# A change to a kernel

A Trainium2 kernel in raw Bass. Each change is traced through the code before it is run; then its result is given, and at the end why.

## The inputs

From the reference program:

~~~python
kernel_name = 'mk_seq_preln_d1_jaxref_r8_be47e3'
~~~

The reference program's inputs, by name, type and shape:

~~~text
L0_attn_x: float32 [2, 1024, 128]
L0_attn_Wq: float32 [128, 128]
L0_attn_bq: float32 [128]
L0_attn_Wk: float32 [128, 128]
L0_attn_bk: float32 [128]
L0_attn_Wv: float32 [128, 128]
L0_attn_bv: float32 [128]
L0_attn_Wo: float32 [128, 128]
L0_attn_bo: float32 [128]
L0_ffn_Wq: float32 [128, 128]
L0_ffn_bq: float32 [128]
L0_ffn_Wk: float32 [128, 128]
L0_ffn_bk: float32 [128]
L0_ffn_Wv: float32 [128, 128]
L0_ffn_bv: float32 [128]
L0_ffn_Wp: float32 [128, 128]
L0_ffn_bp: float32 [128]
L0_ffn_Wr: float32 [15, 128]
L0_ffn_br: float32 [15]
L0_ffn_Ws: float32 [2, 128]
L0_ffn_bs: float32 [2]
L0_ffn_temperature: float32 [16, 1, 1]
L0_ffn_query_embedding: float32 [16, 1, 8]
~~~

## The kernel

This version passes the check below. Parts that the changes do not touch are left out, as marked.

~~~python
import concourse.bass as bass
from concourse import mybir
from contextlib import ExitStack
F32 = mybir.dt.float32
BF16 = mybir.dt.bfloat16
ALU = mybir.AluOpType
ACT = mybir.ActivationFunctionType
AX = mybir.AxisListType
B, S, D, H = 2, 1024, 128, 16
DH = D // H
TILES = S // 128
HALF = 512
PAIRS = H // 2
SEGMENTS = 2 * B
ALL_PAIRS = SEGMENTS * PAIRS
NG = H - 1
TOP = 3
EPS = 1e-5
COMBOS = 6
CROWS = COMBOS * DH
MROWS = 3 * DH
MAIN_PARTS = {"q": (0, 0, 1), "k": (1, 0, 0)}
VROW = DH + 1
VPAIR = 2 * TILES * VROW
TURN_STEP = 5
AHEAD = 4
FIRST_AHEAD = 2
FIRST_STEPS = {0: (2, 1, 1, 1, 1, 1, 1, 1), 1: (1, 1, 1, 1, 1, 1, 2, 1)}
W_COLS = {}
_at = 0
for _name, _n in (("q1", D), ("k1", D), ("v1", D), ("o1", D), ("q2", D), ("k2", D), ("v2", D),
                  ("p2", D + NG + 2), ("ident", D), ("heads", H), ("sums", 4)):
    W_COLS[_name] = (_at, _at + _n)
    _at += _n
W_WIDTH = _at
COLS = ["bq1", "bk1", "bq2", "bk2", "qe", "temp"]
R_COLS = {}
_at = 0
for _name, _n in (("bv1", D), ("bo1", D), ("bv2", D), ("bp", D), ("brs", NG + 2)):
    R_COLS[_name] = (_at, _at + _n)
    _at += _n
R_WIDTH = _at
OUTW = D + NG + 2
LAST = D - 2 * DH
EXTRA = {}
def _plan():
    def put(at, kind, g, n):
        EXTRA[at] = (kind, g, n)
    for at, kind, n in (((1, 0), "t", 0), ((1, 1), "t", 1), ((1, 2), "q", 0), ((1, 5), "q", 1),
                        ((1, 7), "k", 0), ((2, 1), "k", 1), ((2, 3), "v", 0), ((2, 5), "v", 1)):
        put(at, kind, 1, n)
    for b in range(B):
        p = PAIRS * (b + 1) + 1
        for s, kind, n in ((1, "y", 0), (2, "y", 1), (6, "t", 0), (7, "t", 1), (8, "q", 0), (9, "q", 1),
                           (10, "n", 0), (11, "k", 0), (14, "k", 1), (15, "v", 0), (16, "v", 1),
                           (18, "r", 0), (22, "r", 1)):
            put((p + s // TILES, s % TILES), kind, b if kind == "y" else B + b, n)
    for n, s in enumerate((5, 6, 7)):
        put((ALL_PAIRS - 2, s), "z", 0, n)
_plan()
SUMS_STEP, SUMS_AT = 6, [PAIRS, 2 * PAIRS, 3 * PAIRS]
def later(p, s, steps):
    return (p + (s + steps) // TILES, (s + steps) % TILES)
def at_step(work, p, s):
    return work.get((p, s), []) if isinstance(p, int) else []
def extra_at(p, s):
    return [EXTRA[p, s]] if isinstance(p, int) and (p, s) in EXTRA else []
def extras_before(p, s=0):
    return sum(at < (p, s) for at in EXTRA)
def due(p, s):
    if not isinstance(p, int) or p not in FIRST_STEPS:
        return [(1 + (s + AHEAD) // TILES, (s + AHEAD) % TILES)]
    done = FIRST_AHEAD + sum(sum(FIRST_STEPS[q]) - TILES for q in range(p)) + sum(FIRST_STEPS[p][:s])
    return [(1 + i // TILES, i % TILES) for i in range(done, done + FIRST_STEPS[p][s])]
def moe_attention_program(nc, x, wmat, wcol, wrow, out, qc, kc, os_, rs_):
    ctx = ExitStack()
    with ctx:
        def sb(name, shape, dt=F32):
            return ctx.enter_context(nc.sbuf_tensor(name, shape, dt))
        def sem(name):
            return ctx.enter_context(nc.semaphore(name))
        X = sb("X", [128, B, TILES, D])
        W = sb("W", [128, W_WIDTH])
        C = sb("C", [128, len(COLS)])
        R = sb("R", [128, R_WIDTH])
# ... lines 86 to 98 left out
        XN = sb("XN", [128, TILES, D])
        XNT = sb("XNT", [128, S])
        QT = sb("QT", [128, S])
        QR = sb("QR", [128, S])
        KR = sb("KR", [128, S])
        QB = sb("QB", [128, 3, S], BF16)
        KB = sb("KB", [128, 3, S], BF16)
        SQ = sb("SQ", [128, S])
        N2 = sb("N2", [128, TILES * H])
        RN = sb("RN", [128, TILES * H])
        RH = sb("RH", [128, S])
        VA = sb("VA", [128, ALL_PAIRS, VPAIR])
        STQ = sb("STQ", [128, 2, 2, S], BF16)
        STK = sb("STK", [128, 2, S], BF16)
        MXQ = sb("MXQ", [128, 2, 2, S], BF16)
        MXK = sb("MXK", [128, 2, S], BF16)
        VR = sb("VR", [128, 2, VPAIR])
        NM = sb("NM", [128, 2, 2 * TILES])
        NB = sb("NB", [2 * TILES, 2, 2, 128], BF16)
        PT = sb("PT", [128, 2, 4, HALF])
        E = sb("E", [128, 2, HALF])
        ON = sb("ON", [128, S])
        DEN = sb("DEN", [128, S])
        DC = sb("DC", [128, 128])
        RC = sb("RC", [128, 128])
        RDEN = sb("RDEN", [128, S])
        WL = sb("WL", [128, 2, 2 * OUTW + 2])
        RS = sb("RS", [128, TILES, 2])
        ONN = sb("ONN", [128, S])
        Z = sb("Z", [128, TILES, OUTW])
        GL = sb("GL", [128, TILES, NG + 2])
        GE = sb("GE", [128, TILES, NG + 2])
        GM = sb("GM", [128, 2, TILES])
        T8 = sb("T8", [128, TILES, 8])
        GS = sb("GS", [128, 2, TILES])
        GR = sb("GR", [128, 2, TILES])
        G3 = sb("G3", [128, 3, TILES])
        SW = sb("SW", [128, TILES, 2])
        gate = sb("gate", [128, TILES])
        ST = ctx.enter_context(nc.psum_tensor("ST", [128, 2, HALF], F32))
        MX = ctx.enter_context(nc.psum_tensor("MX", [128, 2, 2 * HALF], F32))
        PV = ctx.enter_context(nc.psum_tensor("PV", [128, HALF], F32))
        XB = ctx.enter_context(nc.psum_tensor("XB", [128, HALF], F32))
        last_bank = [XB[:, :], MX[:, 0, 0:HALF], MX[:, 0, HALF:]]
        pair_bank = [ST[:, 0, :], ST[:, 1, :], MX[:, 1, 0:HALF], MX[:, 1, HALF:], PV[:, :], *last_bank]
        wide_bank = [ST[:, 0, :], ST[:, 1, :], MX[:, 0, 0:HALF], MX[:, 0, HALF:]]
        first_bank = {("t", 0): ST[:, 0, :], ("t", 1): ST[:, 1, :], ("q", 0): MX[:, 0, 0:HALF],
                      ("q", 1): MX[:, 0, HALF:], ("k", 0): MX[:, 1, 0:HALF], ("k", 1): MX[:, 1, HALF:],
                      ("v", 0): XB[:, :], ("v", 1): PV[:, :]}
        FIRST = [("t", 0), ("t", 1), ("q", 0), ("k", 0), ("q", 1), ("k", 1), ("v", 0), ("v", 1)]
        x_loaded = [sem(f"x_loaded{b}") for b in range(B)]
        w_loaded = sem("w_loaded")
        ones_ready = sem("ones_ready")
        fill_ready = sem("fill_ready")
        ld_queries = sem("ld_queries")
        ld_first = sem("ld_first")
        scaled = sem("scaled")
        pv_zero = sem("pv_zero")
        small_act = sem("small_act")
        small_ready = sem("small_ready")
        ld_mx = [sem(f"ld_mx{u}") for u in range(2)]
        ld_st = [sem(f"ld_st{u}") for u in range(2)]
        ld_m = [sem(f"ld_m{u}") for u in range(2)]
        st_ready, exp_done = sem("st_ready"), sem("exp_done")
        mx_ready, mx_taken = sem("mx_ready"), sem("mx_taken")
        nm_first, nm_ready = sem("nm_first"), sem("nm_ready")
        pv_done, evac = sem("pv_done"), sem("evac")
        e_store = [sem(f"e_store{u}") for u in range(2)]
        first_full = sem("first_full")
        xb_full = sem("xb_full")
        stats_dve, var_ready, ln_pool = sem("stats_dve"), sem("var_ready"), sem("ln_pool")
        xn_first, xn_ready = sem("xn_first"), sem("xn_ready")
        xnt_ready = sem("xnt_ready")
        q_first, q_rest, q_second = sem("q_first"), sem("q_rest"), sem("q_second")
        k_first, k_rest, k_second = sem("k_first"), sem("k_rest"), sem("k_second")
        v_ready, sq_act, n_act = sem("v_ready"), sem("sq_act"), sem("n_act")
        rn_ready, q_normed = sem("rn_ready"), sem("q_normed")
        q_third, k_third, q_pool = sem("q_third"), sem("k_third"), sem("q_pool")
        first_main, first_rest = sem("first_main"), sem("first_rest")
        main_stored, rest_stored = sem("main_stored"), sem("rest_stored")
        on_loaded, dc_loaded, dc_ready, rc_stored, r_loaded = (sem("on_loaded"), sem("dc_loaded"),
                                                               sem("dc_ready"), sem("rc_stored"), sem("r_loaded"))
        on_ready = sem("on_ready")
        wl_zero, wl_sums, wl_loaded = sem("wl_zero"), sem("wl_sums"), sem("wl_loaded")
        last_loaded = [sem(f"last_loaded{half}") for half in range(2)]
        last_inverse, last_ready = sem("last_inverse"), sem("last_ready")
        pair_ready, rs_ready, pair_added = sem("pair_ready"), sem("rs_ready"), sem("pair_added")
        biased, y_taken = sem("biased"), sem("y_taken")
        z_ready, z_taken = sem("z_ready"), sem("z_taken")
        g_dve, g_act, out_ready, out_stored = sem("g_dve"), sem("g_act"), sem("out_ready"), sem("out_stored")
        ITERATIONS = ALL_PAIRS // 2
        SPANS = [(0, 1), (1, 2), (2, 4), (4, 5), (5, 6), (6, 8), (8, 9), (9, 10), (10, 12), (12, 13), (13, 15), (15, 16)]
        def xb_use(p, s):
            return p + 1 + extras_before(p, s) + (s >= TURN_STEP)
        G_STEPS, G_BEFORE = 18, 5
        block = ctx.enter_context(nc.Block())
        def wait(eng, s, value):
            if not isinstance(value, int) or value > 0:
                eng.wait_ge(s, value)
        def wide(p, s):
            return isinstance(p, int) and (p, s) >= (ALL_PAIRS - 2, TURN_STEP)
        def score_bank(p, s, j):
            return wide_bank[j] if wide(p, s) else ST[:, j % 2, :]
        def load_first(eng, kind, part):
            for c in range(3):
                for hh in range(2):
                    if MAIN_PARTS[kind][c] == part:
                        rows = slice(64 * hh + DH * c, 64 * hh + DH * (c + 1))
                        head = slice(DH * hh, DH * (hh + 1))
                        to, source = ((MXQ[rows, 0, hh, :], QB[head, part, :]) if kind == "q" else
                                      (MXK[rows, 0, :], KB[head, 2 - part, :]))
                        eng.dma_start(to, source).then_inc(ld_queries if (kind, part) == ("q", 0) else ld_first, 16)
        def store_main(eng, g, q=True):
            for c, part in enumerate(MAIN_PARTS["q" if q else "k"]):
                eng.dma_start((qc if q else kc)[c, D * g:D * (g + 1), :], QB[:, part, :] if q else KB[:, 2 - part, :])\
                   .then_inc(main_stored if g else first_main, 16)
        def store_rest(eng, g, q=True):
            scratch, B3 = (qc, QB) if q else (kc, KB)
            eng.dma_start(scratch[3:6, D * g:D * (g + 1), :].rearrange("c p t -> p c t"), B3[:, :, :])\
               .then_inc(rest_stored if g else first_rest, 16)
        MAIN, REST = 6 * 16, 2 * 16
        @block.sync
        def _(sp):
            for b in range(B):
                sp.dma_start(X[:, b], x[b * S:(b + 1) * S].rearrange("(t p) c -> p t c", p=128))\
                  .then_inc(x_loaded[b], 16)
                if b == 0:
                    sp.dma_start(W[:, :], wmat).then_inc(w_loaded, 16)
                    sp.dma_start(C[:, :], wcol).then_inc(w_loaded, 16)
                    sp.dma_start(R[:, :], wrow.to_broadcast([128, R_WIDTH])).then_inc(w_loaded, 16)
            def load_max(p, u):
                for hh in range(2):
                    rows = slice(64 * hh, 64 * hh + MROWS)
                    sp.dma_start(MXQ[rows, u, hh, :], qc[0:3, bass.ds(DH * (2 * p + hh), DH), :]).then_inc(ld_mx[u], 16)
                    sp.dma_start(MXK[rows, u, :], kc[0:3, bass.ds(DH * (2 * p + hh), DH), :]).then_inc(ld_mx[u], 16)
            def load_scores(p, u):
                for hh in range(2):
                    sp.dma_start(STQ[64 * hh:64 * hh + CROWS, u, hh, :], qc[:, bass.ds(DH * (2 * p + hh), DH), :])\
                      .then_inc(ld_st[u], 16)
                    sp.dma_start(STK[64 * hh:64 * hh + CROWS, u, :], kc[:, bass.ds(DH * (2 * p + hh), DH), :])\
                      .then_inc(ld_st[u], 16)
                sp.dma_start(VR[:, u, :], VA[:, bass.ds(p, 1), :]).then_inc(ld_st[u], 16)
            def load_shift(u):
                for hh in range(2):
                    for part in range(2):
                        r = 64 * hh + CROWS + part
                        sp.dma_start(STQ[r:r + 1, u, hh, :], NB[TILES * hh:TILES * (hh + 1), u, part, :])\
                          .then_inc(ld_m[u], 16)
            def store_result(p, u):
                for hh in range(2):
                    for qh in range(2):
                        g = 2 * hh + qh
                        sp.dma_start(os_[bass.ds(2 * p + hh, 1), qh], E[32 * g:32 * g + VROW, u, :])\
                          .then_inc(e_store[u], 16)
            def pair(p, u, first=False, left=3):
                if left >= 1:
                    if not first:
                        sp.wait_ge(pv_done, TILES * p)
                    load_scores(p + 1, 1 - u)
                if not first:
                    sp.wait_ge(evac, p)
                    store_result(p - 1, 1 - u)
                if left >= 3:
                    sp.wait_ge(mx_ready, 2 * TILES * (p + 2))
                    load_max(p + 3, 1 - u)
                if left >= 1:
                    sp.wait_ge(nm_ready, p + 2)
                    load_shift(1 - u)
            sp.wait_ge(fill_ready, 2)
            for kind, part, there in (("k", 0, k_first), ("q", 1, q_second), ("k", 1, k_second)):
                sp.wait_ge(there, 2)
                load_first(sp, kind, part)
            store_main(sp, 0)
            store_main(sp, 0, q=False)
            sp.wait_ge(first_main, MAIN)
            load_max(1, 1)
            sp.wait_ge(fill_ready, 4)
            sp.wait_ge(q_third, 1)
            store_rest(sp, 0)
            sp.wait_ge(k_third, 1)
            store_rest(sp, 0, q=False)
            sp.wait_ge(first_rest, REST)
            sp.wait_ge(v_ready, 2)
            load_scores(0, 0)
            sp.wait_ge(nm_ready, 1)
            load_shift(0)
            sp.wait_ge(mx_ready, 2 * TILES)
            load_max(2, 0)
            pair(0, 0, first=True)
            with sp.Fori(0, 2) as k:
                pair(2 * k + 1, 1)
                pair(2 * k + 2, 0)
            for g in range(SEGMENTS - 1):
                sp.wait_ge(main_stored, MAIN * (g + 1))
                sp.wait_ge(rest_stored, REST * (g + 1))
# ... lines 294 to 305 left out
                pair(p, p % 2, left=left)
            sp.wait_ge(on_ready, SEGMENTS - 1)
            for u in range(2):
                sp.wait_ge(e_store[u], 64 * (ALL_PAIRS // 2 - u))
            heads = slice(H * (SEGMENTS - 1), H * SEGMENTS - 2)
            for qh in range(2):
                here = slice(qh * HALF, (qh + 1) * HALF)
                sp.dma_start(DEN[0:LAST, here], os_[heads, qh, DH:VROW, :].to_broadcast([H - 2, DH, HALF]))\
                  .then_inc(last_loaded[qh], 16)
                sp.dma_start(ON[0:LAST, here], os_[heads, qh, 0:DH, :]).then_inc(last_loaded[qh], 16)
            for b in range(B):
                for n in range(2):
                    sp.wait_ge(out_ready, 2 * b + n + 1)
                    at = b * S + n * HALF
                    sp.dma_start(out[at:at + HALF].rearrange("(t p) c -> p t c", p=128), X[:, b, 4 * n:4 * n + 4])\
                      .then_inc(out_stored, 16)
            sp.wait_ge(out_stored, 16 * 2 * B)
            sp.wait_ge(rc_stored, 16 * 3)
        @block.tensor
        def _(pe):
            def maxima(pm, u, qt, it):
                if qt == 0 and isinstance(pm, int) and pm == 0:
                    pe.wait_ge(ld_queries, 4 * 16)
                    pe.wait_ge(ld_first, 8 * 16)
                elif qt == 0:
                    pe.wait_ge(ld_mx[u], 64 * (it + u))
                for hh in range(2):
                    wait(pe, mx_taken, 2 * TILES * pm + 2 * qt + hh - 1)
                    for kh in range(2):
                        here = slice(kh * HALF, (kh + 1) * HALF)
                        last = nc.tensor.matmul(MX[:, hh, here], MXQ[:, u, hh, qt * 128:(qt + 1) * 128],
                                                MXK[:, u, here], start=True, stop=True)
                    last.then_inc(mx_ready, 1)
            bank_use = [None]
            def wait_bank(turned):
                if bank_use[0] is None:
                    wait(pe, nm_ready, turned)
                    return
                kind, g, n = bank_use[0]
                if kind == "q" and g >= B:
                    pe.wait_ge(q_first, 2 * g + n + 1)
                elif kind == "n":
                    pe.wait_ge(n_act, g - B + 1)
                elif kind == "r":
                    pe.wait_ge(q_normed, 2 * (g - B) + n + 1)
                else:
                    reader = {"t": xnt_ready, "q": q_rest, "k": k_rest, "v": v_ready, "y": y_taken, "z": z_taken}
                    pe.wait_ge(reader[kind], 2 * g + n + 1)
                bank_use[0] = None
            def turn_maxima(pm, u):
                pe.wait_ge(mx_taken, 2 * TILES * pm + 2 * TILES)
                wait_bank(pm)
                nc.tensor.transpose(XB[0:2 * TILES, 0:128], NM[:, u, :], w["ident"]).then_inc(xb_full, 1)
            def scores(p, u, s, half):
                for hh in range(2):
                    j = 2 * half + hh
                    n = 4 * TILES * p + 4 * s + j
                    if not wide(p, s):
                        wait(pe, exp_done, n - 1)
                    elif wide(*later(p, s, -1)):
                        pe.wait_ge(exp_done, n - 3)
                    elif j < 2:
# ... lines 368 to 371 left out
            def values(p, u, s):
                pe.wait_ge(exp_done, 4 * TILES * p + 4 * s + 4)
                if s == 0:
                    wait(pe, evac, p)
                for j in range(4):
                    half, hh = j // 2, j % 2
                    g = 2 * hh + half
                    v = (hh * TILES + s) * VROW
                    last = nc.tensor.matmul(PV[32 * g:32 * g + VROW, :], VR[:, u, v:v + VROW],
                                            PT[:, s % 2, j, :], start=(s == 0), stop=(s == TILES - 1))
                last.then_inc(pv_done, 1)
            def pair(p, u, it, first=False, left=2):
                pe.wait_ge(ld_st[u], 80 * it + 80)
                pe.wait_ge(ld_m[u], 64 * it + 64)
                for s in range(TILES):
                    if s == TURN_STEP and left >= 1:
                        turn_maxima(p + 1, 1 - u)
                    scores(p, u, s, 0)
                    for i, (ahead, qt) in enumerate(due(p, s)):
                        if i == 1:
                            scores(p, u, s, 1)
                        if ahead <= left:
                            maxima(p + ahead, (u + ahead) % 2, qt, it + (u + ahead) // 2)
                    if len(due(p, s)) == 1:
                        scores(p, u, s, 1)
                    if s > 0:
                        values(p, u, s - 1)
                    elif not first:
                        values(p - 1, 1 - u, TILES - 1)
                    for kind, g, n in extra_at(p, s):
                        wait_bank(min(p + 1 + (s >= TURN_STEP), ALL_PAIRS))
                        tile(kind, g, n, XB[:, :]).then_inc(xb_full, 1)
                        bank_use[0] = (kind, g, n)
            def body(it, first=False, last=False):
                pair(2 * it, 0, it, first, left=1 if last else 2)
                pair(2 * it + 1, 1, it, left=0 if last else 2)
            def tile(kind, g, n, to):
                layer = 1 if g < B else 2
                here = slice(n * HALF, (n + 1) * HALF)
                if kind == "t":
                    if g > 0:
                        pe.wait_ge(xn_ready, 2 * (g - 1) + n + 1)
                    for t in range(4):
                        if g == 0:
                            pe.wait_ge(xn_first, 4 * n + t + 1)
                        last = nc.tensor.transpose(to[:, t * 128:(t + 1) * 128], XN[:, 4 * n + t, :], w["ident"])
                elif kind in ("q", "k"):
                    pe.wait_ge(xnt_ready, 2 * g + n + 1)
                    last = nc.tensor.matmul(to, w[f"{kind}{layer}"], XNT[:, here], start=True, stop=True)
                elif kind == "v":
                    pe.wait_ge(xnt_ready, 2 * g + n + 1)
                    for t in range(4):
                        k = 4 * n + t
                        last = nc.tensor.matmul(to[:, t * 128:(t + 1) * 128], XNT[:, k * 128:(k + 1) * 128],
                                                w[f"v{layer}"], start=True, stop=True)
                elif kind == "n":
                    pe.wait_ge(sq_act, 2 * (g - B) + 2)
                    for t in range(TILES):
                        last = nc.tensor.matmul(to[:, t * H:(t + 1) * H], SQ[:, t * 128:(t + 1) * 128], w["heads"],
                                                start=True, stop=True)
                elif kind == "r":
                    pe.wait_ge(rn_ready, 2 * (g - B) + n + 1)
                    for t in range(4):
                        k = 4 * n + t
                        last = nc.tensor.matmul(to[:, t * 128:(t + 1) * 128], RH[:, k * D:(k + 1) * D], w["ident"],
                                                start=True, stop=True)
                elif kind == "y":
                    pe.wait_ge(on_ready, g + 1)
                    for t in range(4):
                        k = 4 * n + t
                        last = nc.tensor.matmul(to[:, t * 128:(t + 1) * 128], ONN[:, k * 128:(k + 1) * 128],
                                                w["o1"], start=True, stop=True)
                else:
# ... lines 445 to 447 left out
                    for t in range(3 * n, min(3 * n + 3, TILES)):
                        if g == 1:
                            pe.wait_ge(last_ready, 1 + t // 4)
                        last = nc.tensor.matmul(to[:, t % 3 * OUTW:(t % 3 + 1) * OUTW],
                                                ONN[0:rows, t * 128:(t + 1) * 128], w["p2"][0:rows],
                                                start=True, stop=True)
# ... lines 454 to 456 left out
            for kind, n in FIRST:
                tile(kind, 0, n, first_bank[kind, n]).then_inc(first_full, 1)
            for qt in range(TILES):
                maxima(0, 0, qt, 0)
            turn_maxima(0, 0)
            for qt in range(FIRST_AHEAD):
                maxima(1, 1, qt, 0)
            pe.wait_ge(pv_zero, 1)
            for lo, hi in SPANS:
                if hi - lo == 1:
                    body(lo, first=lo == 0, last=hi == ITERATIONS)
                else:
                    wait_bank(2 * lo + 1)
# ... lines 470 to 473 left out
                tile("z", 1, n, last_bank[n]).then_inc(z_ready, 1)
                if n == 0:
                    values(ALL_PAIRS - 1, 1, TILES - 1)
            pe.wait_ge(wl_loaded, 64)
            pe.wait_ge(wl_sums, 1)
            pe.wait_ge(evac, ALL_PAIRS)
            for t in range(TILES):
                if t >= 5:
                    pe.wait_ge(z_taken, 3 + t - 4)
                nc.tensor.matmul(pair_bank[t][:, 0:2 * OUTW + 2], E[:, 1, t % 4 * 128:(t % 4 + 1) * 128],
                                 WL[:, t // 4, :], start=True, stop=True).then_inc(pair_ready, 1)
        @block.scalar
        def _(act):
            def pair(p, u, it, first=False):
                for s in range(TILES):
                    step = TILES * p + s
                    for j in range(4):
                        n = 4 * step + j
                        act.wait_ge(st_ready, n + 1)
                        if j == 0:
                            wait(act, pv_done, step - 1)
                        nc.scalar.activation(PT[:, s % 2, j, :], score_bank(p, s, j), ACT.Exp)\
                          .then_inc(exp_done, 1)
                        if s == 1 and j == 0 and not first:
                            copy_out(p, 1 - u, 64 * (it - 1 + u))
                        if j == 1:
                            for name, g, n, use in at_step(act_reads, p, s):
                                act_extra(name, g, n, use)
                    for name, g, n in at_step(act_follow, p, s):
                        act_extra(name, g, n)
            def copy_out(pairs, u, stored):
                act.wait_ge(pv_done, TILES * pairs)
                wait(act, e_store[u], stored)
                nc.scalar.copy(E[:, u, :], PV[:, :]).then_inc(evac, 1)
            def body(it, first=False):
                pair(2 * it, 0, it, first)
                pair(2 * it + 1, 1, it)
            def act_extra(name, g, n, use=None, full=None):
                here = slice(n * HALF, (n + 1) * HALF)
                layer = 1 if g < B else 2
                src = XB[:, :]
                if full is not None:
                    src = first_bank[name, n] if len(name) == 1 else None
                    if src is not None:
                        act.wait_ge(first_full, full + 1)
                elif len(name) == 1:
                    act.wait_ge(xb_full, use + 1)
                if name == "t":
                    nc.scalar.copy(XNT[:, here], src).then_inc(xnt_ready, 1)
                elif name in ("q", "k"):
                    if n == 0 and g == 1:
                        act.wait_ge(first_main, MAIN)
                        act.wait_ge(first_rest, REST)
                    elif n == 0 and g > 1:
                        act.wait_ge(main_stored, MAIN * (g - 1))
                        act.wait_ge(rest_stored, REST * (g - 1))
                    if name == "k":
                        nc.scalar.activation(KB[:, 2, here], src, ACT.Identity, bias=col[f"bk{layer}"])\
                          .then_inc(k_first, 1)
                    elif layer == 1:
                        nc.scalar.activation(QB[:, 0, here], src, ACT.Identity, bias=qbias[:, :])\
# ... lines 535 to 537 left out
                elif name == "q second":
                    act.wait_ge(q_rest, 2 * g + n + 1)
                    nc.scalar.copy(QB[:, 1, here], QR[:, here]).then_inc(q_second, 1)
                elif name == "k second":
                    act.wait_ge(k_rest, 2 * g + n + 1)
                    nc.scalar.copy(KB[:, 1, here], KR[:, here]).then_inc(k_second, 1)
                elif name == "squares":
                    act.wait_ge(q_first, 2 * g + n + 1)
# ... lines 546 to 551 left out
            def gates(b):
                act.wait_ge(g_dve, G_STEPS * b + G_BEFORE)
                nc.scalar.activation(GE[:, :, :], GL[:, :, :], ACT.Exp).then_inc(g_act, 1)
# ... lines 555 to 575 left out
            for (p, s), (kind, g, n) in sorted(EXTRA.items()):
                if kind in ("t", "q", "k", "n"):
                    act_reads.setdefault(later(p, s, 1), []).append((kind, g, n, xb_use(p, s)))
                if kind == "k" or (kind == "q" and g < B):
                    act_follow.setdefault(later(p, s, 2), []).append((kind + " second", g, n))
                elif kind == "q":
                    act_follow.setdefault(later(p, s, 1), []).append(("squares", g, n))
                if kind == "z" and n == 2:
                    act_follow.setdefault(later(p, s, 1), []).append(("gates", g, n))
            for lo, hi in SPANS:
                if hi - lo == 1:
                    body(lo, first=lo == 0)
                else:
                    with act.Fori(lo, hi) as it:
# ... lines 590 to 593 left out
        def _(dve):
            def maximum(pm, u, qt):
                for hh in range(2):
                    dve.wait_ge(mx_ready, 2 * TILES * pm + 2 * qt + hh + 1)
                    c = hh * TILES + qt
                    nc.vector.tensor_reduce(NM[:, u, c:c + 1], MX[:, hh, :], AX.X, ALU.max, negate=True)\
                      .then_inc(mx_taken, 1)
            def split_maxima(pm, u, stored, use):
                dve.wait_ge(xb_full, use + 1)
                wait(dve, ld_m[u], stored)
                nc.vector.tensor_copy(NB[:, u, 0, :], XB[0:2 * TILES, 0:128]).then_inc(nm_first, 1)
                dve.wait_ge(nm_first, pm + 1)
                nc.vector.tensor_tensor(NB[:, u, 1, :], XB[0:2 * TILES, 0:128], NB[:, u, 0, :], ALU.subtract)\
                  .then_inc(nm_ready, 1)
            def pair(p, u, it, extras, left=2):
                for s in range(TILES):
                    if s == TURN_STEP and left >= 1:
                        split_maxima(p + 1, 1 - u, 64 * (it + u), p + 1 + extras)
                    for ahead, qt in due(p, s):
                        if ahead <= left:
                            maximum(p + ahead, (u + ahead) % 2, qt)
                    for kind, g, n in at_step(norm_steps, p, s):
                        if kind == "stats":
                            token_stats(g, g % B, n)
                        else:
                            norm(g)
                    if s == SUMS_STEP and isinstance(p, int) and p in SUMS_AT:
                        reciprocals(SUMS_AT.index(p))
                    extras += len(extra_at(p, s))
                    for kind, g, n, use in at_step(dve_reads, p, s):
                        dve_extra(kind, g, n, XB[:, :], use)
                        if kind == "z" and n == 2:
                            gates(0)
            def body(it, extras, last=False):
                pair(2 * it, 0, it, extras, left=1 if last else 2)
                if isinstance(it, int):
                    extras = extras_before(2 * it + 1)
                pair(2 * it + 1, 1, it, extras, left=0 if last else 2)
            def dve_extra(kind, g, n, src, use=None, full=None):
                layer = 1 if g < B else 2
                here = slice(n * HALF, (n + 1) * HALF)
                if kind in ("q", "k"):
                    dve.wait_ge(q_first if kind == "q" else k_first, 2 * g + n + 1)
                    rest, part = (QR, QB[:, 0, here]) if kind == "q" else (KR, KB[:, 2, here])
                    bias = qbias[:, :] if kind == "q" else col[f"bk{layer}"]
                    nc.vector.scalar_tensor_tensor(rest[:, here], src, bias, part, ALU.add, ALU.subtract)\
                      .then_inc(q_rest if kind == "q" else k_rest, 1)
                    return
# ... lines 642 to 662 left out
            def take_z(n, src):
                m = min(3, TILES - 3 * n)
                return nc.vector.tensor_copy(Z[:, 3 * n:3 * n + m, :],
                                             src[:, 0:m * OUTW].rearrange("p (t c) -> p t c", t=m))\
                         .then_inc(z_taken, 1)
            def token_stats(g, b, n):
                if g >= B:
                    dve.wait_ge(y_taken, 2 * b + n + 1)
                for t in range(4 * n, 4 * n + 4):
                    last = nc.vector.bn_stats(stats[:, t, :], X[:, b, t, :])
                last.then_inc(stats_dve, 1)
            def norm(g):
                wait(dve, ln_pool, 2 * g)
                dve.wait_ge(stats_dve, 3 * g + 2)
                for t in range(TILES):
                    last = nc.vector.bn_aggr(mv[:, t, :], stats[:, t, :])
                last.then_inc(stats_dve, 1)
                dve.wait_ge(stats_dve, 3 * g + 3)
                nc.vector.tensor_scalar(var[:, :], mv[:, :, 1], EPS, None, ALU.add).then_inc(var_ready, 1)
                nc.vector.tensor_scalar(neg_mean[:, :], mv[:, :, 0], -1.0, None, ALU.mult).then_inc(var_ready, 1)
            def reciprocals(e):
                dve.wait_ge(dc_loaded, 16 * e + 16)
                nc.vector.reciprocal(RC[:, :], DC[:, :]).then_inc(dc_ready, 1)
            def gates(b):
                steps = [0]
                def then(ins):
                    steps[0] += 1
                    ins.then_inc(g_dve, 1)
                    dve.wait_ge(g_dve, G_STEPS * b + steps[0])
# ... lines 692 to 695 left out
                then(nc.vector.tensor_tensor(GL[:, :, :], Z[:, :, D:OUTW],
                                             row["brs"].unsqueeze(1).to_broadcast([128, TILES, NG + 2]), ALU.add))
                part = [slice(0, NG), slice(NG, NG + 2)]
                for i in range(2):
                    then(nc.vector.tensor_reduce(GM[:, i, :], GL[:, :, part[i]], AX.X, ALU.max))
                for i in range(2):
                    n = part[i].stop - part[i].start
                    then(nc.vector.tensor_tensor(GL[:, :, part[i]], GL[:, :, part[i]],
                                                 GM[:, i, :].unsqueeze(2).to_broadcast([128, TILES, n]),
                                                 ALU.subtract))
# ... lines 706 to 710 left out
                for i in range(2):
                    then(nc.vector.tensor_reduce(GS[:, i, :], GE[:, :, part[i]], AX.X, ALU.add))
                then(nc.vector.reciprocal(GR[:, :, :], GS[:, :, :]))
                then(nc.vector.tensor_reduce(G3[:, 0, :], T8[:, :, 0:TOP], AX.X, ALU.add))
                then(nc.vector.tensor_tensor(G3[:, 0, :], G3[:, 0, :], GR[:, 0, :], ALU.mult))
                then(nc.vector.tensor_tensor(SW[:, :, :], GE[:, :, part[1]],
                                             GR[:, 1, :].unsqueeze(2).to_broadcast([128, TILES, 2]), ALU.mult))
                then(nc.vector.tensor_tensor(G3[:, 1, :], SW[:, :, 0], SW[:, :, 1], ALU.add))
# ... lines 719 to 734 left out
            for n in range(2):
                token_stats(0, 0, n)
            norm(0)
            nc.vector.memset(STK[:, :, :], 1.0).then_inc(fill_ready, 1)
            dve.wait_ge(w_loaded, 48)
# ... lines 740 to 752 left out
            nc.vector.tensor_copy(WL[:, :, 2 * OUTW:], w["sums"].rearrange("p (a h) -> p a h", a=2)).then_inc(wl_sums, 1)
            for qt in range(TILES):
                maximum(0, 0, qt)
            split_maxima(0, 0, 0, 0)
            nc.vector.memset(PV[:, :], 0.0).then_inc(pv_zero, 1)
            for qt in range(FIRST_AHEAD):
                maximum(1, 1, qt)
            dve.wait_ge(small_act, 2)
            nc.vector.scalar_tensor_tensor(head_scale[:, :], col["temp"], 0.0, soft[:, 2:3], ALU.max, ALU.add)\
              .then_inc(small_ready, 1)
            dve.wait_ge(small_ready, 3)
            nc.vector.tensor_scalar(head_scale[:, :], head_scale[:, :], DH ** -0.5, None, ALU.mult)\
              .then_inc(small_ready, 1)
            dve.wait_ge(x_loaded[1], 16)
            dve_reads = {}
            for (p, s), (kind, g, n) in sorted(EXTRA.items()):
                if kind in ("v", "y", "z", "r"):
                    dve_reads.setdefault((p, s), []).append((kind, g, n, xb_use(p, s)))
                elif kind == "k" or (kind == "q" and g < B):
                    dve_reads.setdefault(later(p, s, 1), []).append((kind, g, n, xb_use(p, s)))
            norm_steps = {(0, 1): [("stats", 1, 0)], (0, 2): [("stats", 1, 1)], (0, 3): [("norm", 1, 0)]}
            for (p, s), (kind, g, n) in EXTRA.items():
                if kind == "y":
                    norm_steps.setdefault(later(p, s, 1), []).append(("stats", g + B, n))
                if kind == "y" and n == 1:
                    norm_steps.setdefault(later(p, s, 2), []).append(("norm", g + B, n))
            for lo, hi in SPANS:
                extras = extras_before(2 * lo)
                if hi - lo == 1:
                    body(lo, extras, last=hi == ITERATIONS)
                else:
                    with dve.Fori(lo, hi) as it:
                        body(it, extras)
            for half in range(2):
                here = slice(half * HALF, (half + 1) * HALF)
                dve.wait_ge(last_loaded[half], 32)
                nc.vector.reciprocal(RDEN[0:LAST, here], DEN[0:LAST, here]).then_inc(last_inverse, 1)
                dve.wait_ge(last_inverse, half + 1)
                nc.vector.tensor_tensor(ONN[0:LAST, here], ON[0:LAST, here], RDEN[0:LAST, here], ALU.mult)\
                  .then_inc(last_ready, 1)
            for n in range(3):
                dve.wait_ge(z_ready, n + 1)
                take_z(n, last_bank[n])
            dve.wait_ge(z_taken, 6)
            for i in range(TILES + 2):
                if i < TILES:
                    dve.wait_ge(pair_ready, i + 1)
                    nc.vector.reciprocal(RS[:, i, :], pair_bank[i][:, 2 * OUTW:2 * OUTW + 2]).then_inc(rs_ready, 1)
                for hh in range(2):
                    t = i - 1 - hh
                    if not 0 <= t < TILES:
                        continue
                    if hh == 0:
# ... lines 806 to 813 left out
        def _(pool):
            nc.gpsimd.memset(VA[:, :, :], 1.0).then_inc(ones_ready, 1)
            def norm(g, b):
                pool.wait_ge(var_ready, 2 * g + 1)
                if g == 1:
                    pool.wait_ge(xn_first, TILES)
                elif g > 1:
                    pool.wait_ge(xn_ready, 2 * (g - 1))
                nc.gpsimd.tensor_tensor(rstd[:, :], var[:, :], half_neg[:, 0:TILES], ALU.pow).then_inc(ln_pool, 1)
                pool.wait_ge(ln_pool, 2 * g + 1)
                pool.wait_ge(var_ready, 2 * g + 2)
                nc.gpsimd.tensor_tensor(shift[:, :], neg_mean[:, :], rstd[:, :], ALU.mult).then_inc(ln_pool, 1)
                if g == 0:
                    return
                pool.wait_ge(ln_pool, 2 * g + 2)
                wait(pool, xnt_ready, 2 * g)
                for t in range(TILES):
                    last = nc.gpsimd.tensor_scalar(XN[:, t, :], X[:, b, t, :], rstd[:, t:t + 1],
                                                   shift[:, t:t + 1], ALU.mult, ALU.add)
                    if t % 4 == 3:
                        last.then_inc(xn_ready, 1)
            def third(g, layer):
                if layer == 1:
                    pool.wait_ge(q_second, 2 * g + 2)
                    nc.gpsimd.tensor_tensor(QB[:, 2, :], QR[:, :], QB[:, 1, :], ALU.subtract).then_inc(q_third, 1)
                pool.wait_ge(k_second, 2 * g + 2)
                nc.gpsimd.tensor_tensor(KB[:, 0, :], KR[:, :], KB[:, 1, :], ALU.subtract).then_inc(k_third, 1)
            def store(g, q):
                store_main(pool, g, q)
                store_rest(pool, g, q)
            def queries2(g):
                k = [6 * (g - B)]
                def then(ins):
                    k[0] += 1
                    ins.then_inc(q_pool, 1)
                    pool.wait_ge(q_pool, k[0])
# ... lines 850 to 864 left out
            def add_bias(b, layer):
                if layer == 1 and b == 0:
                    pool.wait_ge(xn_first, TILES)
                else:
                    pool.wait_ge(xn_ready, 2 * (B * (layer - 1) + b))
                nc.gpsimd.tensor_tensor(X[:, b], X[:, b], row["bo1" if layer == 1 else "bp"].unsqueeze(1)
                                        .to_broadcast([128, TILES, D]), ALU.add).then_inc(biased, 1)
            def reload(e):
                for u in range(2):
                    pool.wait_ge(e_store[u], 256 * e + 256)
                wait(pool, on_ready, e)
                for qh in range(2):
                    here = slice(qh * HALF, (qh + 1) * HALF)
                    src = os_[H * e:H * (e + 1), qh]
                    pool.dma_start(ON[:, here], src[:, 0:DH, :]).then_inc(on_loaded, 16)
            def divide(e):
                heads = slice(H * e, H * (e + 1))
                pool.dma_start(DC[:, :], os_[heads, :, DH, :].rearrange("h a (k n) -> (h a) k n", n=128))\
                    .then_inc(dc_loaded, 16)
                pool.wait_ge(dc_ready, e + 1)
                pool.dma_start(rs_[heads].rearrange("h (k n) -> (h k) n", n=128), RC[:, :]).then_inc(rc_stored, 16)
                pool.wait_ge(rc_stored, 16 * e + 16)
                pool.dma_start(RDEN[:, :], rs_[heads].unsqueeze(1).to_broadcast([H, DH, S])).then_inc(r_loaded, 16)
                pool.wait_ge(r_loaded, 16 * e + 16)
                pool.wait_ge(on_loaded, 32 * e + 32)
                nc.gpsimd.tensor_tensor(ONN[:, :], ON[:, :], RDEN[:, :], ALU.mult).then_inc(on_ready, 1)
            norm(0, 0)
            pool.wait_ge(fill_ready, 2)
            pool.wait_ge(q_first, 2)
            load_first(pool, "q", 0)
            pool.wait_ge(w_loaded, 48)
            third(0, 1)
            norm(1, 1)
            for b in range(B):
                add_bias(b, 1)
            third(1, 1)
            pool.wait_ge(q_third, 2)
            store(1, True)
            pool.wait_ge(k_third, 2)
            store(1, False)
            for b in range(B):
                reload(b)
                divide(b)
                norm(B + b, b)
                add_bias(b, 2)
                queries2(B + b)
                store(B + b, True)
                third(B + b, 2)
                pool.wait_ge(k_third, B + b + 1)
                store(B + b, False)
            reload(2)
            divide(2)
_INS = ["x", "wmat", "wcol", "wrow"]
def kernel(**inputs):
# ... lines 919 to 926 left out
    eye = np.eye(D, dtype=f)
    heads = np.kron(np.eye(H, dtype=f), np.ones((DH, 1), f))
    sums = np.zeros((D, 2, 2), f)
    for hh in range(2):
        for half in range(2):
            sums[32 * (2 * hh + half) + DH, half, hh] = 1
    arrays = {
        "x": np.ascontiguousarray(L1["x"].reshape(B * S, D)),
        "wmat": np.ascontiguousarray(np.concatenate(
            [L1["Wq"].T, L1["Wk"].T, L1["Wv"].T, L1["Wo"].T, L2["Wq"].T, L2["Wk"].T, L2["Wv"].T,
             L2["Wp"].T, L2["Wr"].T, L2["Ws"].T, eye, heads, sums.reshape(D, 4)], axis=1)),
        "wcol": np.ascontiguousarray(np.stack(
            [L1["bq"], L1["bk"], L2["bq"], L2["bk"], L2["query_embedding"].reshape(D),
# ... lines 940 to 944 left out
    args = [nc.dram_tensor(n, arrays[n].shape, F32, kind="ExternalInput").ap() for n in _INS]
    args.append(nc.dram_tensor("out", (B * S, D), F32, kind="ExternalOutput").ap())
    args.append(nc.dram_tensor("q_parts", (COMBOS, SEGMENTS * D, S), BF16).ap())
    args.append(nc.dram_tensor("k_parts", (COMBOS, SEGMENTS * D, S), BF16).ap())
    args.append(nc.dram_tensor("head_sums", (SEGMENTS * H, 2, VROW, HALF), F32).ap())
    args.append(nc.dram_tensor("reciprocals", (SEGMENTS * H, S), F32).ap())
# ... lines 951 to 954 left out
~~~

## The check

Each version is built for the chip and then run in the instruction-level simulator with its race detector on. The run must end, and the outputs must be finite and agree with the reference within bounds. A version can fail by a data race, a semaphore race, a deadlock, NaN or inf, wrong values, a read of memory that it has not written, or a refusal by the build. The simulator fills memory that was never written with NaN and refuses most reads of bytes that still belong to an earlier tile. The race detector takes semaphore waits and drains, with what follows from them, as order. Queue order serves between TensorE's matmuls and transposes, except in the row-tile case below; on another engine it does not order a compute instruction's write after an earlier compute instruction's read, whatever the distance. It also counts as data races, when nothing orders them, two engines on one PSUM bank and 32-partition quadrant, reads included; two matmuls from different row tiles of one tiling mode into one bank and quadrant; and two Pool instructions in which different Q7 cores both read or both write the same 16 partitions, the cores being counted from each operand's start partition. A wait on an engine's compute instruction covers its earlier compute instructions. Most reads of SBUF or PSUM bytes last written under another tensor's name are refused, padding included.

## Change 1, to the kernel above

~~~diff
--- before.py
+++ after.py
@@ -151,7 +151,7 @@
         ones_ready = sem("ones_ready")
         fill_ready = sem("fill_ready")
         ld_queries = sem("ld_queries")
-        ld_first = sem("ld_first")
+        ld_first = [sem(f"ld_first{hh}") for hh in range(2)]
         scaled = sem("scaled")
         pv_zero = sem("pv_zero")
         small_act = sem("small_act")
@@ -199,15 +199,16 @@
             return isinstance(p, int) and (p, s) >= (ALL_PAIRS - 2, TURN_STEP)
         def score_bank(p, s, j):
             return wide_bank[j] if wide(p, s) else ST[:, j % 2, :]
-        def load_first(eng, kind, part):
+        def load_first(eng, kind, part, heads):
             for c in range(3):
-                for hh in range(2):
+                for hh in heads:
                     if MAIN_PARTS[kind][c] == part:
                         rows = slice(64 * hh + DH * c, 64 * hh + DH * (c + 1))
                         head = slice(DH * hh, DH * (hh + 1))
                         to, source = ((MXQ[rows, 0, hh, :], QB[head, part, :]) if kind == "q" else
                                       (MXK[rows, 0, :], KB[head, 2 - part, :]))
-                        eng.dma_start(to, source).then_inc(ld_queries if (kind, part) == ("q", 0) else ld_first, 16)
+                        eng.dma_start(to, source)\
+                            .then_inc(ld_queries if (kind, part) == ("q", 0) else ld_first[hh], 16)
         def store_main(eng, g, q=True):
             for c, part in enumerate(MAIN_PARTS["q" if q else "k"]):
                 eng.dma_start((qc if q else kc)[c, D * g:D * (g + 1), :], QB[:, part, :] if q else KB[:, 2 - part, :])\
@@ -265,9 +266,13 @@
                     sp.wait_ge(nm_ready, p + 2)
                     load_shift(1 - u)
             sp.wait_ge(fill_ready, 2)
-            for kind, part, there in (("k", 0, k_first), ("q", 1, q_second), ("k", 1, k_second)):
-                sp.wait_ge(there, 2)
-                load_first(sp, kind, part)
+            sp.wait_ge(k_first, 2)
+            load_first(sp, "k", 0, (0, 1))
+            for hh in range(2):
+                for kind, there in (("q", q_second), ("k", k_second)):
+                    if hh == 0:
+                        sp.wait_ge(there, 2)
+                    load_first(sp, kind, 1, (hh,))
             store_main(sp, 0)
             store_main(sp, 0, q=False)
             sp.wait_ge(first_main, MAIN)
@@ -326,10 +331,11 @@
             def maxima(pm, u, qt, it):
                 if qt == 0 and isinstance(pm, int) and pm == 0:
                     pe.wait_ge(ld_queries, 4 * 16)
-                    pe.wait_ge(ld_first, 8 * 16)
                 elif qt == 0:
                     pe.wait_ge(ld_mx[u], 64 * (it + u))
                 for hh in range(2):
+                    if qt == 0 and isinstance(pm, int) and pm == 0:
+                        pe.wait_ge(ld_first[hh], 4 * 16)
                     wait(pe, mx_taken, 2 * TILES * pm + 2 * qt + hh - 1)
                     for kh in range(2):
                         here = slice(kh * HALF, (kh + 1) * HALF)
@@ -891,7 +897,7 @@
             norm(0, 0)
             pool.wait_ge(fill_ready, 2)
             pool.wait_ge(q_first, 2)
-            load_first(pool, "q", 0)
+            load_first(pool, "q", 0, (0, 1))
             pool.wait_ge(w_loaded, 48)
             third(0, 1)
             norm(1, 1)
~~~

### Trace

1. The hunks, in order.
 - `ld_first` becomes a list of two semaphores, one per `hh`.
 - `load_first` takes `heads`. Its DMAs into `MXQ[rows, 0, hh, :]` and `MXK[rows, 0, :]` now increment `ld_first[hh]`, except ("q", 0), which stays on `ld_queries`.
 - The sync block issues k part 0 for both heads. It then issues q part 1 and k part 1 for head 0, and then the same two for head 1.
 - In `maxima`, `pe.wait_ge(ld_first, 8 * 16)` is removed. `pe.wait_ge(ld_first[hh], 4 * 16)` is placed inside the `hh` loop for pm 0, qt 0.
 - The Pool call passes `(0, 1)`.

2. Do the counts match? `MAIN_PARTS["q"] = (0, 0, 1)`, so part 0 matches c = 0 and 1, which is two DMAs per head and four in all. They give `ld_queries` 64, which equals the wait `4 * 16`. For q part 1 only c = 2 matches, one DMA per head. `MAIN_PARTS["k"] = (1, 0, 0)`, so k part 0 matches c = 1 and 2, two per head, and k part 1 matches c = 0, one per head. Each `ld_first[hh]` therefore receives 2 + 1 + 1 = 4 DMAs, or 64. The wait asks for 64, the full count, so no partial sum of several DMAs can meet it.

3. Can the sync block stall? It waits for `fill_ready` 2, `k_first` 2, then in the hh = 0 trip `q_second` 2 and `k_second` 2. The hh = 1 trip has no wait of its own and follows both. These are the same waits in the same order as before, and no producer of them gains a wait. Every PE wait has a count that arrives, so no cycle is added.

4. Are the DMA sources ready in the hh = 1 trip? It reads `QB[8:16, 1, :]` and `KB[8:16, 1, :]`. `q_second` at 2 and `k_second` at 2 cover both halves of part 1, and sync waited for both earlier in its program. This is closed by `sp.wait_ge(there, 2)` under `if hh == 0`.

5. Which bytes does each DMA write? With `rows = slice(64 * hh + DH * c, 64 * hh + DH * (c + 1))` and DH = 8:
 - Head 0, k: `MXK[8:16, 0]`, `MXK[16:24, 0]` (part 0), `MXK[0:8, 0]` (part 1).
 - Head 1, k: `MXK[72:80, 0]`, `MXK[80:88, 0]` (part 0), `MXK[64:72, 0]` (part 1).
 - q part 1: `MXQ[16:24, 0, 0, :]` for head 0, and `MXQ[80:88, 0, 1, :]` for head 1.
 MXQ has a separate slab for each head in its third index. MXK has no head index: both heads share one slab per `u`.

6. Which bytes does the first matmul read? For pm = 0, u = 0, qt = 0, hh = 0 it is `nc.tensor.matmul(MX[:, hh, here], MXQ[:, u, hh, qt * 128:(qt + 1) * 128], MXK[:, u, here], ...)`. The stationary operand is `MXQ[:, 0, 0, 0:128]`, and the moving operand is `MXK[:, 0, 0:512]`, both on all 128 partitions. The kh = 1 matmul reads `MXK[:, 0, 512:1024]`. Both read partitions 64 to 87 of MXK, which are head 1's rows.

7. What has PE waited for at that point? It has `ld_queries` at 64, covering only MXQ parts 0, and `ld_first[0]` at 64, counting only head 0's DMAs. The `mx_taken` value is 0 + 0 + 0 - 1 = -1, so `wait` emits nothing. PE's earlier waits in `tile` for group 0 concern XN and XNT, and XNT precedes the projections, so they say nothing of a load into MXK. `ld_first[1]` is awaited only in the hh = 1 trip, after both hh = 0 matmuls.

8. Could `ld_first[0]` reaching 64 imply head 1's writes? Head 1's k part 0 DMAs are issued by sync before head 0's last load, on the same queue. The Trainium skill's page "DMA: Bandwidth & Descriptors" states that completion is not FIFO per issuing engine and that the completion semaphore is the order an author has. Whether those two stay unordered is left open. Head 1's k part 1 DMA into `MXK[64:72, 0, :]` is issued even later than head 0's k part 1, so it can begin after `ld_first[0]` is already at 64. No line places it before the PE read.

9. Does the arithmetic remove the hazard? The design suits rows of `MXQ[:, 0, 0, :]` outside head 0 that contribute nothing, presumably zero, so the values may survive. The fill lines are among those left out, and nothing is claimed of them. The access is nonetheless a 128-partition read of bytes under a concurrent DMA write, and no zero factor orders the two.

10. Remaining places. For hh = 1, PE has both semaphores at 64, so every row of MXQ and MXK is landed. For qt = 1 to 7 no new wait is needed, as PE already passed both in its program. The later overwrite of slot 0, `load_max(2, 0)`, follows `sp.wait_ge(mx_ready, 2 * TILES)`; mx_ready 16 comes after PE's wait on both heads. The ACT rewrite of QB for g = 1 has the waits on `first_main` and `first_rest`, whose stores sync issues after these loads; its chain through the maxima on PE still includes both `ld_first` counts. The Pool call with `(0, 1)` issues the same four DMAs.

11. Weighing. Counts, sources and progress close. The open place is the hh = 0 pair of matmuls of `maxima(0, 0, 0, 0)`: they read `MXK[64:88, 0, :]`, while head 1's k part 1 load is covered only by `ld_first[1]`, awaited later. The lack of order holds on every schedule. The forecast is that the race detector reports a data race in SBUF between a head 1 DMA write to MXK and that TensorE read.

Verdict before the run: it fails with a data race (chance of passing: 4 in 100).

### Result

The version failed with a data race.

~~~text
RaceCondition: Single-core race (core 0)
READ(MXK) without proper synchronization with prior op WRITE(MXK) that updates ld_first1 to 64, but this READ only waited on ld_first1 >= 0. The prior op is SDMA packets on HWDGE queue of SP (qSPDynamicHW) engines 0,1,2,3,4,5,6,7 (#12 on engine 0).
Prior Instruction I-68 :  SP DMACopy out=[dt.bfloat16@MXK_set+131072:[[2048, 8], [1, 1024]]] in=[dt.bfloat16@KB_set+25600:[[3072, 8], [1, 1024]]] queue=qSPDynamicHW mode=Copy oob_is_err=True cce_op=AluOpType.bypass single_packet=False ant_dge_precooked=False  update:S[ld_first1]+=16
Current Instruction I-965 :  PE Matmult wait:S[ld_first0]>=64 out=[dt.float32@MX_set:[[2048, 128], [1, 512]]] in=[dt.bfloat16@MXK_set:[[2048, 128], [1, 512]], dt.bfloat16@MXQ_set:[[4096, 128], [1, 128]]] start_tensor_calc=True stop_tensor_calc=True tile_size=(128, 128) tile_position=(0, 0) 
~~~

## Trying a fix

Steps 6 and 7 found this fault. I-68, sized 8 by 1024 at offset 131072, which is 64 rows of 2048, is head 1's k part 1 load into `MXK[64:72, 0, :]`. I-965 is the first hh = 0 matmul: it waits for ld_first0 at 64, ld_first1 at 0, and reads 128 partitions.

~~~diff
--- before.py
+++ after.py
@@ -335,11 +335,14 @@
                     pe.wait_ge(ld_mx[u], 64 * (it + u))
                 for hh in range(2):
+                    rows = slice(0, 128)
                     if qt == 0 and isinstance(pm, int) and pm == 0:
                         pe.wait_ge(ld_first[hh], 4 * 16)
+                        if hh == 0:
+                            rows = slice(0, 64)
                     wait(pe, mx_taken, 2 * TILES * pm + 2 * qt + hh - 1)
                     for kh in range(2):
                         here = slice(kh * HALF, (kh + 1) * HALF)
-                        last = nc.tensor.matmul(MX[:, hh, here], MXQ[:, u, hh, qt * 128:(qt + 1) * 128],
-                                                MXK[:, u, here], start=True, stop=True)
+                        last = nc.tensor.matmul(MX[:, hh, here], MXQ[rows, u, hh, qt * 128:(qt + 1) * 128],
+                                                MXK[rows, u, here], start=True, stop=True)
                     last.then_inc(mx_ready, 1)
             bank_use = [None]
~~~

The two early matmuls now read only partitions 0 to 63, where every load is covered by `ld_queries` or `ld_first[0]`. Head 1's rows are first read after `ld_first[1]`. The dropped products are likely zeros, since the fill is left out. The new risk is the 64-row tile among 128-row ones: its banks were freed through the load chain, and `mx_taken` guards their next write. Counts are unchanged, so passing is likely. Chance of passing: 86 in 100.

The patched version passed the check.

The run confirms that both hh = 0 matmuls at qt = 0 are ordered once cut to partitions 0 to 63, and that the outputs stay within bounds; it was not run on a chip. The patch cures the fault, keeps the split and the separate waits, and adds no wait. The forecast's zero products are a guess at left-out fill lines, which the pass does not prove. No other printed place needs mending.

## Why change 1 failed

A matmul needs every load into its operands' full extent, rows meant to be masked included, ordered before it by semaphore waits or drains, with what follows from them, unless that load is itself ordered after the matmul. Before the change `pe.wait_ge(ld_first, 8 * 16)`, with the wait on `ld_queries`, gave this. The rule is in the check's race detector; the Trainium skill's page "DMA: Bandwidth & Descriptors" makes the missing order real on a chip. Whether results suffer there is unclear (not run): zeros in `MXQ` would hide finite old bytes.

The trace in hindsight. The forecast was right. Steps 5 to 7 decided it, with what step 8 says of head 1's k part 1 load, and for that load they hold. That is the load that the message names; the message does not test what step 8 says of head 1's k part 0 loads. Step 9's zero rows were labelled as presumed. The patched version drops those rows from the first two matmuls and its outputs stay within bounds, which agrees with step 9 without proving it, since the fill lines are left out. The failing result shows that the check counts the full 128-partition extent of the operand, whatever a zero factor would do to the values.

To carry over. When one load semaphore is split per head, list the full partition range each matmul operand reads: with a buffer shared by both heads, await both heads' loads before the first matmul, cut its operands to the rows already awaited, or give each head its own buffer, even where the other operand is meant to mask the extra rows.
